# Sixteen-head cross-attention with ReLU projections, masked keys and a residual

A Trainium2 kernel in raw Bass, and a series of changes to it. Each change is traced through the code, then its result is given.

The kernel walks over batches of keys. The tensor engine (PE) projects keys and values into `work_ps`, computes score units for half of the heads and one 128-key tile each, and accumulates value products in `o_ps`; the scalar engine turns score banks into `probs`. The vector engine evacuates `work_ps`, centres the keys by their maximum, masks values by `keep` and normalizes the outputs, while DMAs load keys and replicate them into `k_parts`. Three score slots, a ring of `probs` slots and two parities of `k_parts`, `values` and `query_bd` let batches overlap, and counting semaphores order all of it. Batch 0 is prepared in a prologue that borrows PSUM banks, and a general path recomputes every batch if one fails the check of its score bound or of its kept keys.

## The inputs

The reference program's inputs, by name, type and shape:

~~~text
x: float32 [16, 100, 128]
ctx_1024: float32 [16, 1444, 128]
L0_xattn_Wq: float32 [128, 128]
L0_xattn_bq: float32 [128]
L0_xattn_Wk: float32 [128, 128]
L0_xattn_bk: float32 [128]
L0_xattn_Wv: float32 [128, 128]
L0_xattn_bv: float32 [128]
~~~

## The kernel

This version passes the check below. Parts that the changes do not touch are left out, as marked.

~~~python
from contextlib import ExitStack
import concourse.bass as bass
from concourse import mybir
F32 = mybir.dt.float32
F32R = mybir.dt.float32r
I32 = mybir.dt.int32
ALU = mybir.AluOpType
ACT = mybir.ActivationFunctionType
AX = mybir.AxisListType
P = 128
BANK = 512
SLOTS = 4
HEADS = 16
QUAD = 4
PAIR = 2
VCOLS = 32
SCORE_SLOTS = 3
PROB_SLOTS = 4
LEAD = 2
SHIFT = 40.0
BOUND_LIMIT = 100.0
DEN_FLOOR = 1e-30
WARM_UPS = 9
NEG = float(2 ** 32)
def attention(
    nc: bass.Bass,
    x: bass.AP,
# ... lines 28 to 36 left out
):
    B, SQ, D = x.shape
    SK = ctxT.shape[2]
    DH = D // HEADS
    SCALE = 1.0 / DH ** 0.5
    KT = -(-SK // P)
    SKP = KT * P
    QUADS = HEADS // QUAD
    PAIRS = HEADS // PAIR
    HALVES = 2
    HALF_PAIRS = PAIRS // HALVES
    HALF_QUADS = QUADS // HALVES
    UNITS = KT * HALVES
    QCOLS = QUAD * SQ
    PCOLS = PAIR * SQ
    VW = D + 1
    VGROUP = 3
    VGROUPS = KT // VGROUP
    KCHUNKS = SKP // BANK
    QB = 4
    QGROUPS = B // QB
    assert D == P and DH * QUAD == 32 and VGROUP * VW <= BANK and HALF_PAIRS * VCOLS == P
    assert LEAD * HALF_QUADS == VGROUPS and UNITS % SCORE_SLOTS == 0 and UNITS % PROB_SLOTS == 0 and B % 2 == 0 and B % QB == 0
    assert QB * SQ <= BANK and 2 * QB * SQ <= SK and QGROUPS <= QUADS and QCOLS <= BANK and HALVES * PCOLS <= BANK
    KPIECES = 2
    Q_BANKS = (0, 5, 6, 7)
    K_BANKS = (1, 2, 3)
    V_BANKS = (0, 1, 2, 3)
    Q_SPREAD_BANK = 4
    K_SPREAD_BANKS = (4, 5, 6, 7)
    REPLICAS = SLOTS * QUADS
    Q_HIGH_AT, Q_LOW_AT, K_HIGH_AT, K_LOW_AT, SELECTOR_SLOTS = 0, 2, 6, 7, 11
    ctx = ExitStack()
    with ctx:
        def sb(name, shape, dt=F32):
            return ctx.enter_context(nc.sbuf_tensor(name, shape, dt))
        def sem(name):
            return ctx.enter_context(nc.semaphore(name))
# ... lines 75 to 77 left out
        bq_sb = sb("bq_sb", [P, 1])
        bk_sb = sb("bk_sb", [P, 1])
        bv_sb = sb("bv_sb", [P, D])
        ident = sb("ident", [P, P])
        blockmask = sb("blockmask", [P, QUAD])
        selectors = sb("selectors", [P, QUADS, SELECTOR_SLOTS, 32], F32R)
        shift_sb = sb("shift_sb", [P, 1])
        unused = sb("unused", [P, 1])
        keyT = sb("keyT", [P, 2, SKP])
        queryT = sb("queryT", [P, B * SQ])
        query_rep = sb("query_rep", [P, QUADS, B * SQ], F32R)
        query_bd = sb("query_bd", [P, 2, QUADS, QCOLS], F32R)
        k_raw = sb("k_raw", [P, SKP])
# ... lines 91 to 126 left out
        psum = ctx.enter_context(nc.psum_tensor("psum", [P, SCORE_SLOTS * HALF_QUADS + 2, BANK], F32))
# ... lines 128 to 135 left out
        wk_loaded = sem("wk_loaded")
        wv_loaded = sem("wv_loaded")
        x_loaded = sem("x_loaded")
        first_keys_loaded = [sem(f"first_keys_loaded{c}") for c in range(KCHUNKS)]
        key_loaded = [sem("even_keys_loaded"), sem("odd_keys_loaded")]
        pads_zeroed = sem("pads_zeroed")
        consts_ready = sem("consts_ready")
        ones_ready = sem("ones_ready")
        table_loaded = sem("table_loaded")
        values_zeroed = sem("values_zeroed")
        ident_ready = sem("ident_ready")
        mask_step = sem("mask_step")
        q_projected = sem("q_projected")
# ... lines 149 to 201 left out
        WORKS = KCHUNKS + VGROUPS
        def works_before(b):
            return 0 if isinstance(b, int) and b == 0 else (WORKS + 1) * b - 1
        def pairs_loop(eng, first, last, body):
            with nc.Fori(0, (last - first) // 2, engines=[eng.engine], hint_back_edge=True) as i:
                for k in range(2):
                    body(first + k + 2 * i, (first + k) % 2)
        def general_path(eng, body, after=lambda: None):
            eng.wait_ge(path_chosen, 1)
            passed = eng.value_load(bounded[0:1, 0:1], min_val=0, max_val=B)
            with eng.If(passed < B):
                with nc.Fori(0, B, engines=[eng.engine]) as b:
                    body(b)
                after()
        def row(ap, b):
            return ap[b] if isinstance(b, int) else ap[bass.ds(b, 1)].rearrange("a p n -> (a p) n")
        block = ctx.enter_context(nc.Block())
        @block.sync
        def _(sp):
            def load_keys(b, parity):
                sp.dma_start(keyT[:, parity, 0:SK], row(ctxT, b)).then_inc(key_loaded[parity], 16)
            def replicate(parity, source, slots):
                for t in range(QUADS):
                    for s in slots:
                        sp.dma_start(k_parts[32 * s:32 * s + 32, parity, t, 0:SK].bitcast(F32),
                                     source[32 * t:32 * t + 32, :].bitcast(F32)).then_inc(k_replicated, 16)
            def spread_keys(b, parity):
                sp.wait_ge(k_high_ready, b + 1)
                replicate(parity, k_high, (0, 2))
                sp.wait_ge(k_low_ready, b + 1)
                replicate(parity, k_low, (1, 3))
            def store(b):
                sp.wait_ge(out_ready, b + 1)
                src = out_sb[:, b, :] if isinstance(b, int) else \
                    out_sb[:, bass.ds(b, 1), :].rearrange("q a d -> q (a d)")
                sp.dma_start(row(out, b), src).then_inc(out_stored, 16)
# ... lines 238 to 246 left out
            for ready, count, source, slots in ((q_relued, 2 * QGROUPS, q_high, (0, 1)), (q_split, 3, q_low, (2, 3))):
                sp.wait_ge(ready, count)
                for t in range(QUADS):
                    for n in slots:
                        sp.dma_start(
                            query_rep[32 * n:32 * n + 32, t, :].rearrange("p (g n) -> p g n", n=QB * SQ).bitcast(F32),
                            source[32 * t:32 * t + 32].bitcast(F32)).then_inc(q_replicated, 16)
            def batch(b, parity, more=True, before=True):
                if more:
                    if before:
                        sp.wait_ge(work_free, works_before(b))
                    else:
                        sp.wait_ge(first_evacuated, KCHUNKS + VGROUPS)
                    load_keys(b + 2, parity)
                if before:
                    sp.wait_ge(scores_ready, UNITS * b)
                else:
                    sp.wait_ge(first_q_selected, 1)
                    sp.wait_ge(q_replicated, 16 * REPLICAS)
                spread_keys(b + 1, 1 - parity)
                if before:
                    store(b - 1)
# ... lines 269 to 275 left out
            def general(b):
                sp.dma_start(keyT[:, 0, 0:SK], row(ctxT, b)).then_inc(g_loaded, 16)
                sp.wait_ge(g_out_made, b + 1)
                sp.dma_start(row(out, b), g_out[:]).then_inc(g_stored, 16)
            general_path(sp, general, lambda: sp.wait_ge(g_stored, 16 * B))
        @block.gpsimd
        def _(pool):
            nc.gpsimd.memset(shift_sb[:], SHIFT).then_inc(consts_ready, 1)
            selected = selectors[:].bitcast(F32)
            nc.gpsimd.memset(selected, 0.0).then_inc(selecting, 1)
            pool.wait_ge(selecting, 1)
            for ones_at in (selected[:, :, 0:2], selected[:, :, 4:7], selected[:, :, 8:9], selected[:, :, 10:11]):
                nc.gpsimd.memset(ones_at, 1.0).then_inc(selecting, 1)
            pool.wait_ge(selecting, 5)
            nc.gpsimd.affine_select(out=selectors[:], in_=selected, compare_op=ALU.is_equal, fill=0.0, base=0,
                                    pattern=[[-32, QUADS], [0, SELECTOR_SLOTS], [-1, 32]], channel_multiplier=1
                                    ).then_inc(selecting, 1)
            nc.gpsimd.memset(blockmask[:], 1.0).then_inc(mask_step, 1)
            pool.wait_ge(mask_step, 1)
            for s in range(SLOTS):
                part = blockmask[32 * s:32 * s + 32, :]
                nc.gpsimd.affine_select(out=part, in_=part, compare_op=ALU.is_ge, fill=0.0, base=0,
                                        pattern=[[-DH, QUAD]], channel_multiplier=1).then_inc(mask_step, 1)
            pool.wait_ge(mask_step, 1 + SLOTS)
            for s in range(SLOTS):
                part = blockmask[32 * s:32 * s + 32, :]
                nc.gpsimd.affine_select(out=part, in_=part, compare_op=ALU.is_ge, fill=0.0, base=DH - 1,
                                        pattern=[[DH, QUAD]], channel_multiplier=-1).then_inc(mask_step, 1)
            pool.wait_ge(mask_step, 1 + 2 * SLOTS)
            nc.gpsimd.memset(keyT[:, :, SK:SKP], 0.0).then_inc(pads_zeroed, 1)
            nc.gpsimd.memset(wv_sb[:, D:VW], 1.0).then_inc(pads_zeroed, 1)
            nc.gpsimd.memset(ident[:], 0.0).then_inc(ident_ready, 1)
            pool.wait_ge(ident_ready, 1)
            nc.gpsimd.affine_select(out=ident[:], in_=ident[:], compare_op=ALU.not_equal, fill=1.0, base=0,
                                    pattern=[[-1, P]], channel_multiplier=1).then_inc(ident_ready, 1)
            pool.wait_ge(ident_ready, 2)
            nc.gpsimd.memset(values[:, 0, :, :, PAIR * DH + 1:], 0.0).then_inc(values_zeroed, 1)
            nc.gpsimd.memset(k_parts[:, :, :, SK:SKP].bitcast(F32), 0.0).then_inc(pads_zeroed, 1)
            nc.gpsimd.memset(head_sum[:], 1.0).then_inc(selectors_ready, 1)
            pool.wait_ge(selectors_ready, 1)
            nc.gpsimd.affine_select(out=head_sum[:], in_=head_sum[:], compare_op=ALU.is_ge, fill=0.0, base=0,
                                    pattern=[[-DH, HEADS]], channel_multiplier=1).then_inc(selectors_ready, 1)
            pool.wait_ge(selectors_ready, 2)
            nc.gpsimd.affine_select(out=head_sum[:], in_=head_sum[:], compare_op=ALU.is_ge, fill=0.0,
                                    base=DH - 1, pattern=[[DH, HEADS]], channel_multiplier=-1
                                    ).then_inc(selectors_ready, 1)
            pool.wait_ge(q_projected, QGROUPS)
            nc.gpsimd.memset(values[:, 1, :, :, PAIR * DH + 1:], 0.0).then_inc(values_zeroed, 1)
        @block.scalar
        def _(act):
            act.dma_start(wq_sb[:], Wq).then_inc(wq_loaded, 16)
            act.dma_start(xT_sb[:, 0:QB * SQ].rearrange("p (b q) -> p b q", b=QB), xT[:, 0:QB, :]
                          ).then_inc(first_xT_loaded, 16)
            act.dma_start(bq_sb[:], bq).then_inc(bq_loaded, 16)
            act.dma_start(bk_sb[:], bk).then_inc(bk_loaded, 16)
            act.dma_start(xT_sb[:, QB * SQ:].rearrange("p (b q) -> p b q", q=SQ), xT[:, QB:, :]
                          ).then_inc(xT_loaded, 16)
            def relu_queries(g):
                act.wait_ge(q_projected, g + 1)
                for target in (queryT[:, g * QB * SQ:(g + 1) * QB * SQ], q_high[:, g, :]):
                    nc.scalar.activation(target, psum[:, Q_BANKS[g], 0:QB * SQ], ACT.Relu, bias=bq_sb[:]
                                         ).then_inc(q_relued, 1)
            act.wait_ge(consts_ready, 1)
            nc.scalar.activation(unused[:], shift_sb[:], ACT.Exp).then_inc(table_loaded, 1)
            act.wait_ge(bq_loaded, 16)
            relu_queries(0)
            act.wait_ge(first_q_selected, 1)
            act.wait_ge(mask_step, 1 + 2 * SLOTS)
            for h in range(QUAD):
                nc.scalar.activation(query_bd[:, 0, :, h * SQ:(h + 1) * SQ],
                                     psum[:, Q_SPREAD_BANK, 0:QUADS * SQ].rearrange("p (t q) -> p t q", q=SQ),
                                     ACT.Copy, scale=blockmask[:, h:h + 1]).then_inc(first_q_spread, 1)
            for g in range(1, QGROUPS):
                relu_queries(g)
            for c in range(KCHUNKS):
                end = min((c + 1) * BANK, SK)
                for t in range(QUADS):
                    act.wait_ge(first_k_selected, c * QUADS + t + 1)
                    nc.scalar.activation(k_parts[:, 0, t, c * BANK:end], psum[:, K_SPREAD_BANKS[t], 0:end - c * BANK],
                                         ACT.Copy).then_inc(first_k_spread, 1)
            def batch(b, parity):
                for u in range(UNITS):
                    act.wait_ge(scores_ready, UNITS * b + u + 1)
                    if not isinstance(b, int) or b > 0 or u >= PROB_SLOTS:
                        act.wait_ge(pv_done, UNITS * b + u + 1 - PROB_SLOTS)
                    nc.scalar.activation(probs[:, u % PROB_SLOTS], scores_ps[:, u % SCORE_SLOTS, :, 0:QCOLS],
                                         ACT.Exp, bias=shift_sb[:], scale=SCALE).then_inc(probs_ready, 1)
            batch(0, 0)
            pairs_loop(act, 1, B - 1, batch)
            batch(B - 1, 1)
            def general(b):
                with nc.Fori(0, HEADS, engines=[act.engine]) as h:
                    n = b * HEADS + h
                    act.wait_ge(g_masked, 4 * n + 4)
                    nc.scalar.activation(g_scores[:, 0:SK], g_scores[:, 0:SK], ACT.Exp, bias=g_stat[:, 1:2],
                                         accum_out=g_stat[:, 2:3]).then_inc(g_exped, 1)
            general_path(act, general)
        @block.tensor
        def _(pe):
            def work(index):
                if not isinstance(index, int) or index > 0:
                    pe.wait_ge(work_free, index)
            def project_keys(bank, parity, c, part, parts):
                end = min((c + 1) * BANK, SK)
                step = BANK // parts
                at, to = c * BANK + part * step, min(c * BANK + (part + 1) * step, end)
                return nc.tensor.matmul(bank[:, at - c * BANK:to - c * BANK], wk_sb[:], keyT[:, parity, at:to],
                                        start=True, stop=True)
            def project_values(bank, parity, g, n):
                kt = g * VGROUP + n
                return nc.tensor.matmul(bank[:, n * VW:(n + 1) * VW], keyT[:, parity, kt * P:(kt + 1) * P],
                                        wv_sb[:], start=True, stop=True)
            def transpose_outputs():
                for n in range(HALVES * PAIR):
                    mm = nc.tensor.transpose(work_ps[0:SQ, n * P:(n + 1) * P], o_sb[:, n * SQ:(n + 1) * SQ],
                                             ident[:])
                return mm
            def prepare(b, parity, k, piece, index):
                if k == 0 and piece == 0:
                    pe.wait_ge(key_loaded[parity], 8 * (b - parity) + 16 * parity)
                if piece == 0:
                    work(index)
                if k < KCHUNKS:
                    mm = project_keys(work_ps, parity, k, piece, KPIECES)
                else:
                    mm = project_values(work_ps, parity, k - KCHUNKS, piece)
                if piece == (KPIECES if k < KCHUNKS else VGROUP) - 1:
                    mm.then_inc(work_filled, 1)
            def scores(b, parity, u):
                kt, half = divmod(u, HALVES)
                if u == 0 and isinstance(b, int) and b == 0:
                    pe.wait_ge(first_k_spread, KCHUNKS * QUADS)
                    pe.wait_ge(first_q_spread, QUAD)
                elif u == 0:
                    pe.wait_ge(k_replicated, 16 * REPLICAS * b)
                    pe.wait_ge(qbd_ready, b)
                if not isinstance(b, int) or b > 0 or u >= SCORE_SLOTS:
                    pe.wait_ge(probs_ready, UNITS * b + u + 1 - SCORE_SLOTS)
                for n in range(HALF_QUADS):
                    t = half * HALF_QUADS + n
                    mm = nc.tensor.matmul(scores_ps[:, u % SCORE_SLOTS, n, 0:QCOLS],
                                          k_parts[:, parity, t, kt * P:(kt + 1) * P],
                                          query_bd[:, parity, t, :], start=True, stop=True)
                mm.then_inc(scores_ready, 1)
            def value_products(b, parity, u):
                kt, half = divmod(u, HALVES)
                if u == 0:
                    pe.wait_ge(v_ready, (KT + 1) * (b + 1))
                    if not isinstance(b, int) or b > 0:
                        pe.wait_ge(o_copied, b)
                pe.wait_ge(probs_ready, UNITS * b + u + 1)
                for c in range(HALF_PAIRS):
                    n, off = divmod(c * PCOLS, QCOLS)
                    mm = nc.tensor.matmul(
                        o_ps[c * VCOLS:(c + 1) * VCOLS, half * PCOLS:(half + 1) * PCOLS],
                        values[:, parity, kt, half * HALF_PAIRS + c, :],
                        probs[:, u % PROB_SLOTS, n, off:off + PCOLS],
                        start=(u == 0), stop=(kt == KT - 1), skip_group_check=True)
                mm.then_inc(pv_done, 1)
            OUTPUTS = (-1, 0)
            K, V = 0, KCHUNKS
            SIDE_WORK = (
                ((), ((K, 0), (K, 1)), (), (), ((K + 1, 0), (K + 1, 1))),
                ((), ((K + 2, 0), (K + 2, 1)), (), (), (OUTPUTS,)),
                ((), ((V, 0),), ((V, 1),), ((V, 2),), ()),
                ((), ((V + 1, 0),), ((V + 1, 1),), ((V + 1, 2),), ()),
                ((), ((V + 2, 0),), ((V + 2, 1),), ((V + 2, 2),), ()),
                ((), ((V + 3, 0),), ((V + 3, 1),), ((V + 3, 2),), ()),
            )
            GROUP = UNITS // len(SIDE_WORK)
            assert GROUP * len(SIDE_WORK) == UNITS and GROUP <= PROB_SLOTS and GROUP + 1 == len(SIDE_WORK[0])
            def batch(b, parity, first=False, last=False):
                used = works_before(b)
                def side_work(steps):
                    nonlocal used
                    for step in steps:
                        k, piece = step
                        if step == OUTPUTS:
                            if not first:
                                work(used)
                                pe.wait_ge(o_copied, b)
                                transpose_outputs().then_inc(work_filled, 1)
                                used = used + 1
                        elif not last:
                            prepare(b + 1, 1 - parity, k, piece, used)
                            if piece == (KPIECES if k < KCHUNKS else VGROUP) - 1:
                                used = used + 1
                for group, places in enumerate(SIDE_WORK):
                    side_work(places[0])
                    for n in range(GROUP):
                        u = group * GROUP + n
                        if u + LEAD < UNITS:
                            scores(b, parity, u + LEAD)
                        elif not last:
                            scores(b + 1, 1 - parity, u + LEAD - UNITS)
                        side_work(places[1 + n])
                    if last and group == len(SIDE_WORK) // 2:
                        check_batches(used)
                    for n in range(GROUP):
                        value_products(b, parity, group * GROUP + n)
                return used
            def check_batches(used):
                pe.wait_ge(selectors_ready, 3)
                work(used)
                pe.wait_ge(bound_made, B)
                nc.tensor.matmul(work_ps[0:B, 0:HEADS], bound_terms[:], head_sum[:], start=True, stop=True)
                pe.wait_ge(kept_counted, B)
                nc.tensor.matmul(work_ps[0:B, HEADS:HEADS + 1], kept_keys[:], ones[:, 0:1],
                                 start=True, stop=True).then_inc(checks_summed, 1)
                pe.wait_ge(check_step, 4)
                nc.tensor.matmul(work_ps[0:1, 0:1], batch_checks[:, 3:4], ones[0:B, 0:1],
                                 start=True, stop=True).then_inc(checks_summed, 1)
            def project_queries(g):
                nc.tensor.matmul(psum[:, Q_BANKS[g], 0:QB * SQ], wq_sb[:], xT_sb[:, g * QB * SQ:(g + 1) * QB * SQ],
                                 start=True, stop=True).then_inc(q_projected, 1)
            def select(bank, t, high, low, high_at, low_at):
                nc.tensor.matmul(bank, selectors[:, t, high_at:high_at + SLOTS, :], high, start=True, stop=False)
                return nc.tensor.matmul(bank, selectors[:, t, low_at:low_at + SLOTS, :], low, start=False, stop=True)
            pe.wait_ge(ones_ready, 1)
            for _ in range(WARM_UPS):
                nc.tensor.matmul(psum[:, Q_SPREAD_BANK, 0:P], ones[:], ones[:], start=True, stop=True)
            pe.wait_ge(wq_loaded, 16)
# ... lines 498 to 505 left out
            for t in range(QUADS):
                mm = select(psum[:, Q_SPREAD_BANK, t * SQ:(t + 1) * SQ], t, q_high[:, 0, 0:SQ], q_low[:, 0, 0:SQ],
                            Q_HIGH_AT, Q_LOW_AT)
            mm.then_inc(first_q_selected, 1)
            pe.wait_ge(xT_loaded, 16)
            for g in range(1, QGROUPS):
# ... lines 512 to 515 left out
            for g in range(VGROUPS):
                if g > 0:
                    pe.wait_ge(first_evacuated, g)
                for n in range(VGROUP):
                    mm = project_values(psum[:, V_BANKS[g], :], 0, g, n)
                mm.then_inc(first_projected, 1)
            for c in range(KCHUNKS):
                end = min((c + 1) * BANK, SK)
# ... lines 524 to 527 left out
                for t in range(QUADS):
                    if c > 0:
                        pe.wait_ge(first_k_spread, (c - 1) * QUADS + t + 1)
                    elif t > 0:
                        pe.wait_ge(q_relued, 2 * (t + 1))
                    else:
                        pe.wait_ge(first_q_spread, QUAD)
                    select(psum[:, K_SPREAD_BANKS[t], 0:end - c * BANK], t, k_high[:, c * BANK:end],
                           k_low[:, c * BANK:end], K_HIGH_AT, K_LOW_AT).then_inc(first_k_selected, 1)
            pe.wait_ge(pads_zeroed, 3)
            pe.wait_ge(ident_ready, 2)
            for u in range(LEAD):
                pe.wait_ge(first_evacuated, KCHUNKS + (u + 1) * HALF_QUADS)
                scores(0, 0, u)
            batch(0, 0, first=True)
            pairs_loop(pe, 1, B - 1, batch)
            used = batch(B - 1, 1, last=True)
            pe.wait_ge(path_chosen, 1)
            pe.wait_ge(o_copied, B)
            transpose_outputs().then_inc(work_filled, 1)
            def general(b):
                pe.wait_ge(g_loaded, 16 * (b + 1))
                for c in range(KCHUNKS):
                    nc.tensor.matmul(psum[:, c, :], wk_sb[:], keyT[:, 0, c * BANK:(c + 1) * BANK],
                                     start=True, stop=True)
                    nc.tensor.matmul(psum[:, KCHUNKS + c, :], ones[:], keyT[:, 0, c * BANK:(c + 1) * BANK],
                                     start=True, stop=True).then_inc(g_projected, 1)
                pe.wait_ge(g_keys_made, 3 * (b + 1))
                for kt in range(KT):
                    c, n = divmod(kt, BANK // P)
                    nc.tensor.matmul(psum[:, c, n * P:(n + 1) * P], keyT[:, 0, kt * P:(kt + 1) * P],
                                     wv_sb[:, 0:D], start=True, stop=True).then_inc(g_values_projected, 1)
                with nc.Fori(0, HEADS, engines=[pe.engine]) as h:
                    n = b * HEADS + h
                    pe.wait_ge(g_prepared, 2 * (b + 1))
                    pe.wait_ge(g_query_made, n + 1)
                    for c in range(KCHUNKS):
                        mm = nc.tensor.matmul(psum[0:SQ, c, :], g_query, g_keys[:, c * BANK:(c + 1) * BANK],
                                              start=True, stop=True)
                    mm.then_inc(g_scored, 1)
                    pe.wait_ge(g_exped, n + 1)
                    for kt in range(KT):
                        c, m = divmod(kt, BANK // P)
                        mm = nc.tensor.transpose(psum[:, KCHUNKS + c, m * P:m * P + SQ],
                                                 g_scores[:, kt * P:(kt + 1) * P], ident[0:SQ, 0:SQ])
                    mm.then_inc(g_transposed, 1)
                    pe.wait_ge(g_copied, n + 1)
                    for kt in range(KT):
                        mm = nc.tensor.matmul(work_ps[0:SQ, 0:DH], g_probsT[:, kt, 0:SQ],
                                              g_values[:, kt, bass.ds(h * DH, DH)],
                                              start=(kt == 0), stop=(kt == KT - 1))
                    mm.then_inc(g_summed, 1)
            general_path(pe, general)
        @block.vector
        def _(dve):
            v = nc.vector
            def read_keys(b, k0, before=True):
                for c in range(KCHUNKS):
                    end = min((c + 1) * BANK, SK)
# ... lines 587 to 592 left out
                    v.tensor_scalar(k_raw[:, c * BANK:end], bank[:, 0:end - c * BANK], bk_sb[:], None,
                                    ALU.add, ALU.max, accum_out=k_chunk_max[:, c:c + 1]).then_inc(free, 1)
            def max_keys(b, parity, k0, before=True):
                dve.wait_ge(work_free if before else first_evacuated, k0 + KCHUNKS)
                v.tensor_reduce(k_max[:, parity:parity + 1], k_chunk_max[:], AX.X, ALU.max).then_inc(k_max_ready, 1)
                dve.wait_ge(k_max_ready, 2 * b + 1)
                v.tensor_scalar(k_max[:, parity:parity + 1], k_max[:, parity:parity + 1], 0.0, None, ALU.max
                                ).then_inc(k_max_ready, 1)
                dve.wait_ge(k_max_ready, 2 * b + 2)
            def center_keys(target, parity, done):
                v.tensor_scalar(target[:, 0:SK], k_raw[:, 0:SK], 0.0, k_max[:, parity:parity + 1], ALU.max, ALU.subtract
                                ).then_inc(done, 1)
            def low_keys(done, at=slice(0, SK)):
                v.tensor_tensor(k_low[:, at], k_cent[:, at], k_high[:, at].bitcast(F32), ALU.subtract
                                ).then_inc(done, 1)
            def bound_scores(b, parity):
                at = slice(b, b + 1) if isinstance(b, int) else bass.ds(b, 1)
                v.tensor_tensor(bound_terms[:, at], k_max[:, parity:parity + 1], q_max[:, at], ALU.mult
                                ).then_inc(bound_made, 1)
            def finish_values(b, parity, g, index, before=True):
# ... lines 613 to 616 left out
                work = bank[:, 0:VGROUP * VW].rearrange("p (n w) -> p n w", w=VW)
                v.tensor_scalar(keep[:, rows], work[:, :, D], 0.0, None, ALU.not_equal).then_inc(keep_ready, 1)
                v.tensor_tensor(v_biased[:, g % 2], work[:, :, 0:D],
                                bv_sb[:].unsqueeze(1).to_broadcast([P, VGROUP, D]), ALU.add
                                ).then_inc(free, 1)
                dve.wait_ge(keep_ready, VGROUPS * b + g + 1)
                dve.wait_ge(free, index + 1)
                for n in range(VGROUP):
                    kt = g * VGROUP + n
                    v.tensor_scalar(values[:, parity, kt, :, 0:PAIR * DH],
                                    v_biased[:, g % 2, n].rearrange("p (a w) -> p a w", w=PAIR * DH),
                                    0.0, keep[:, kt:kt + 1], ALU.max, ALU.mult).then_inc(v_ready, 1)
            def finish_keep(b, parity):
                v.tensor_copy(values[:, parity, :, :, PAIR * DH],
                              keep[:].unsqueeze(2).to_broadcast([P, KT, PAIRS])).then_inc(v_ready, 1)
                at = slice(b, b + 1) if isinstance(b, int) else bass.ds(b, 1)
                v.tensor_reduce(kept_keys[:, at], keep[:], AX.X, ALU.add).then_inc(kept_counted, 1)
            def spread_queries(b, parity):
                src = query_rep[:, :, b * SQ:(b + 1) * SQ] if isinstance(b, int) else \
                    query_rep[:, :, bass.ds(b * SQ, SQ)]
# ... lines 637 to 641 left out
                ins.then_inc(qbd_ready, 1)
            def copy_outputs(b):
                dve.wait_ge(pv_done, UNITS * (b + 1))
                v.tensor_copy(o_sb[:], o_ps[:, 0:HALVES * PCOLS]).then_inc(o_copied, 1)
            def finish_outputs(b, index):
                dve.wait_ge(work_filled, index + 1)
                t = work_ps[0:SQ, :].rearrange("q (rj c w) -> q rj c w", c=HALF_PAIRS, w=VCOLS)
                v.tensor_scalar(inv_den[:], t[:, :, :, PAIR * DH], DEN_FLOOR, None, ALU.max).then_inc(den_read, 1)
                dve.wait_ge(den_read, b + 1)
                v.reciprocal(inv_den[:], inv_den[:]).then_inc(den_inverted, 1)
                dve.wait_ge(den_inverted, b + 1)
                o = o_norm[:].rearrange("q (r c j d) -> q r c j d", r=HALVES, c=HALF_PAIRS, j=PAIR)
                t = work_ps[0:SQ, :].rearrange("q (r j c w) -> q r j c w", r=HALVES, j=PAIR, w=VCOLS)
                i = inv_den[:].rearrange("q (r j) c -> q r j c", j=PAIR)
                for j, done in ((0, o_half_normed), (1, work_free)):
                    v.tensor_tensor(o[:, :, :, j, :], t[:, :, j, :, j * DH:(j + 1) * DH],
                                    i[:, :, j, :].unsqueeze(3).to_broadcast([SQ, HALVES, HALF_PAIRS, DH]),
                                    ALU.mult).then_inc(done, 1)
                dve.wait_ge(o_half_normed, b + 1)
                dve.wait_ge(work_free, index + 1)
                at = slice(b, b + 1) if isinstance(b, int) else bass.ds(b, 1)
                v.scalar_tensor_tensor(out=out_sb[:, at, :].rearrange("q a d -> q (a d)"), in0=o_norm[:],
                                       scalar=q_mask[:, at], in1=x_sb[:, at, :].rearrange("q a d -> q (a d)"),
                                       op0=ALU.mult, op1=ALU.add).then_inc(out_ready, 1)
            def batch(b, parity, first=False, last=False):
                used = works_before(b)
                if not first:
                    copy_outputs(b - 1)
                if not last:
                    read_keys(b + 1, used)
                    max_keys(b + 1, 1 - parity, used)
                    if first:
                        dve.wait_ge(first_k_selected, KCHUNKS * QUADS)
                    else:
                        dve.wait_ge(k_replicated, 16 * REPLICAS * b)
                    center_keys(k_high, 1 - parity, k_high_ready)
                    used = used + KCHUNKS
                if not first:
                    finish_outputs(b - 1, used)
                    used = used + 1
                if not last:
                    center_keys(k_cent, 1 - parity, k_cent_ready)
                    if first:
                        dve.wait_ge(values_zeroed, 2)
                    finish_values(b + 1, 1 - parity, 0, used)
                    dve.wait_ge(k_high_ready, b + 2)
                    dve.wait_ge(k_cent_ready, b + 2)
                    low_keys(k_low_ready)
                    finish_values(b + 1, 1 - parity, 1, used + 1)
                    if first:
                        dve.wait_ge(mask_step, 1 + 2 * SLOTS)
                        dve.wait_ge(q_replicated, 16 * REPLICAS)
                    spread_queries(b + 1, 1 - parity)
                    if first:
                        max_queries()
                        bound_scores(b, parity)
                    bound_scores(b + 1, 1 - parity)
                    finish_values(b + 1, 1 - parity, 2, used + 2)
                    if first:
                        mask_queries()
                    finish_values(b + 1, 1 - parity, 3, used + 3)
                    finish_keep(b + 1, 1 - parity)
                    used = used + VGROUPS
                return used
            def mask_queries():
                dve.wait_ge(x_loaded, 16)
                v.tensor_reduce(q_sum[:], x_sb[:], AX.X, ALU.add).then_inc(q_masked, 1)
                dve.wait_ge(q_masked, 2)
                v.tensor_scalar(q_mask[:], q_sum[:], 0.0, None, ALU.not_equal).then_inc(q_masked, 1)
                dve.wait_ge(q_masked, 3)
            def max_queries():
                v.tensor_reduce(q_max[:], queryT[:].rearrange("p (b q) -> p b q", b=B), AX.X, ALU.max
                                ).then_inc(q_masked, 1)
                dve.wait_ge(q_masked, 1)
            def low_queries(groups, at):
                relued = queryT[:].rearrange("p (g n) -> p g n", n=QB * SQ)
                v.tensor_tensor(q_low[:, groups, at], relued[:, groups, at], q_high[:, groups, at].bitcast(F32),
                                ALU.subtract).then_inc(q_split, 1)
            v.memset(ones[:], 1.0).then_inc(ones_ready, 1)
            dve.wait_ge(q_relued, 2)
            low_queries(slice(0, 1), slice(0, SQ))
# ... lines 723 to 734 left out
            dve.wait_ge(wv_loaded, 32)
            dve.wait_ge(values_zeroed, 1)
            for g in range(VGROUPS):
                finish_values(0, 0, g, KCHUNKS + g, False)
# ... lines 739 to 742 left out
            dve.wait_ge(checks_summed, 1)
            v.tensor_reduce(batch_checks[:, 0:1], work_ps[0:B, 0:HEADS], AX.X, ALU.max).then_inc(check_step, 1)
            v.tensor_scalar(batch_checks[:, 2:3], work_ps[0:B, HEADS:HEADS + 1], 0.5, None, ALU.is_ge
                            ).then_inc(check_step, 1)
# ... lines 747 to 752 left out
            dve.wait_ge(checks_summed, 2)
            v.tensor_copy(bounded[:], work_ps[0:1, 0:1]).then_inc(path_chosen, 1)
            copy_outputs(B - 1)
            finish_outputs(B - 1, used)
            def flat(ap, parts=P):
                return ap.rearrange("p (c n) -> p c n", n=BANK)
            def general(b):
                at = bass.ds(b, 1)
                dve.wait_ge(g_projected, KCHUNKS * (b + 1))
                v.tensor_scalar(flat(g_keys[:]), psum[:, 0:KCHUNKS, :], bk_sb[:], 0.0, ALU.add, ALU.max
                                ).then_inc(g_keys_made, 1)
                v.tensor_scalar(flat(g_keep[:]), psum[:, KCHUNKS:2 * KCHUNKS, :], 0.0, None, ALU.not_equal
                                ).then_inc(g_keys_made, 1)
                dve.wait_ge(g_keys_made, 3 * b + 2)
                v.tensor_scalar(g_mask, g_keep[:], -1.0, NEG, ALU.add, ALU.mult).then_inc(g_keys_made, 1)
                dve.wait_ge(g_values_projected, KT * (b + 1))
                for c in range(KCHUNKS):
                    n = BANK // P
                    ins = v.tensor_tensor(g_values[:, c * n:(c + 1) * n, :],
                                          psum[:, c, :].rearrange("p (n w) -> p n w", w=D),
                                          bv_sb[:].unsqueeze(1).to_broadcast([P, n, D]), ALU.add)
                ins.then_inc(g_prepared, 1)
                dve.wait_ge(g_prepared, 2 * b + 1)
                v.tensor_scalar(g_values, g_values, 0.0, None, ALU.max).then_inc(g_prepared, 1)
                with nc.Fori(0, HEADS, engines=[dve.engine]) as h:
                    n = b * HEADS + h
                    dve.wait_ge(g_keys_made, 3 * (b + 1))
                    v.tensor_scalar(g_query, queryT[:, bass.ds(b * SQ, SQ)], head_sum[:, bass.ds(h, 1)], None,
                                    ALU.mult).then_inc(g_query_made, 1)
                    dve.wait_ge(g_scored, n + 1)
                    v.scalar_tensor_tensor(out=flat(g_scores, SQ), in0=psum[0:SQ, 0:KCHUNKS, :], scalar=SCALE,
                                           in1=flat(g_keep[0:SQ, :]), op0=ALU.mult, op1=ALU.mult
                                           ).then_inc(g_masked, 1)
                    dve.wait_ge(g_masked, 4 * n + 1)
                    v.tensor_tensor(g_scores, g_scores, g_mask[0:SQ], ALU.add).then_inc(g_masked, 1)
                    dve.wait_ge(g_masked, 4 * n + 2)
                    v.tensor_reduce(g_stat[:, 0:1], g_scores[:, 0:SK], AX.X, ALU.max).then_inc(g_masked, 1)
                    dve.wait_ge(g_masked, 4 * n + 3)
                    v.memset(g_scores[:, SK:SKP], 0.0)
                    v.tensor_scalar(g_stat[:, 1:2], g_stat[:, 0:1], -1.0, None, ALU.mult).then_inc(g_masked, 1)
                    dve.wait_ge(g_exped, n + 1)
                    v.reciprocal(g_stat[:, 3:4], g_stat[:, 2:3]).then_inc(g_inverted, 1)
                    dve.wait_ge(g_transposed, n + 1)
                    for c in range(KCHUNKS):
                        m = BANK // P
                        ins = v.tensor_copy(g_probsT[:, c * m:(c + 1) * m, 0:SQ],
                                            psum[:, KCHUNKS + c, :].rearrange("p (n q) -> p n q", q=P)[:, :, 0:SQ])
                    ins.then_inc(g_copied, 1)
                    dve.wait_ge(g_summed, n + 1)
                    dve.wait_ge(g_inverted, n + 1)
                    v.tensor_scalar(g_out[:, bass.ds(h * DH, DH)], work_ps[0:SQ, 0:DH], g_stat[:, 3:4], None,
                                    ALU.mult).then_inc(g_head_done, 1)
                dve.wait_ge(g_head_done, HEADS * (b + 1))
                v.scalar_tensor_tensor(out=g_out[:], in0=g_out[:], scalar=q_mask[:, at],
                                       in1=x_sb[:, at, :].rearrange("q a d -> q (a d)"),
                                       op0=ALU.mult, op1=ALU.add).then_inc(g_out_made, 1)
                dve.wait_ge(g_stored, 16 * (b + 1))
            general_path(dve, general)
def kernel(**inputs):
# ... lines 812 to 827 left out
    args = [nc.dram_tensor(f"in_{name}", value.shape, mybir.dt.from_np(value.dtype), kind="ExternalInput").ap()
            for name, value in arrays.items()]
    args.append(nc.dram_tensor("out", a["x"].shape, F32, kind="ExternalOutput").ap())
# ... lines 831 to 834 left out
~~~

## The check

Each version is built for the chip and then run in the instruction-level simulator with its race detector on. The run must end, and the outputs must be finite and agree with the reference within bounds. A version can fail by a data race (a PSUM bank conflict among them), a semaphore race, a deadlock, NaN or inf, wrong values, a read of memory that it has not written, or a refusal by the build. The simulator fills memory that was never written with NaN and refuses most reads of bytes that still belong to an earlier tile.

## Change 1, to the kernel above

~~~diff
--- before.py
+++ after.py
@@ -17,8 +17,7 @@
 SCORE_SLOTS = 3
 PROB_SLOTS = 4
 LEAD = 2
-SHIFT = 40.0
-BOUND_LIMIT = 100.0
+BOUND_LIMIT = 60.0
 DEN_FLOOR = 1e-30
 WARM_UPS = 9
 NEG = float(2 ** 32)
@@ -56,7 +55,8 @@
     QB = 4
     QGROUPS = B // QB
     assert D == P and DH * QUAD == 32 and VGROUP * VW <= BANK and HALF_PAIRS * VCOLS == P
-    assert LEAD * HALF_QUADS == VGROUPS and UNITS % SCORE_SLOTS == 0 and UNITS % PROB_SLOTS == 0 and B % 2 == 0 and B % QB == 0
+    assert UNITS % SCORE_SLOTS == 0 and UNITS % PROB_SLOTS == 0 and B % 2 == 0 and B % QB == 0
+    assert LEAD * HALF_QUADS == VGROUPS
     assert QB * SQ <= BANK and 2 * QB * SQ <= SK and QGROUPS <= QUADS and QCOLS <= BANK and HALVES * PCOLS <= BANK
     KPIECES = 2
     Q_BANKS = (0, 5, 6, 7)
@@ -280,7 +280,6 @@
             general_path(sp, general, lambda: sp.wait_ge(g_stored, 16 * B))
         @block.gpsimd
         def _(pool):
-            nc.gpsimd.memset(shift_sb[:], SHIFT).then_inc(consts_ready, 1)
             selected = selectors[:].bitcast(F32)
             nc.gpsimd.memset(selected, 0.0).then_inc(selecting, 1)
             pool.wait_ge(selecting, 1)
@@ -335,8 +334,8 @@
                 for target in (queryT[:, g * QB * SQ:(g + 1) * QB * SQ], q_high[:, g, :]):
                     nc.scalar.activation(target, psum[:, Q_BANKS[g], 0:QB * SQ], ACT.Relu, bias=bq_sb[:]
                                          ).then_inc(q_relued, 1)
-            act.wait_ge(consts_ready, 1)
-            nc.scalar.activation(unused[:], shift_sb[:], ACT.Exp).then_inc(table_loaded, 1)
+            act.wait_ge(ones_ready, 1)
+            nc.scalar.activation(unused[:], ones[:, 0:1], ACT.Exp).then_inc(table_loaded, 1)
             act.wait_ge(bq_loaded, 16)
             relu_queries(0)
             act.wait_ge(first_q_selected, 1)
@@ -359,7 +358,7 @@
                     if not isinstance(b, int) or b > 0 or u >= PROB_SLOTS:
                         act.wait_ge(pv_done, UNITS * b + u + 1 - PROB_SLOTS)
                     nc.scalar.activation(probs[:, u % PROB_SLOTS], scores_ps[:, u % SCORE_SLOTS, :, 0:QCOLS],
-                                         ACT.Exp, bias=shift_sb[:], scale=SCALE).then_inc(probs_ready, 1)
+                                         ACT.Exp, scale=SCALE).then_inc(probs_ready, 1)
             batch(0, 0)
             pairs_loop(act, 1, B - 1, batch)
             batch(B - 1, 1)
@@ -403,9 +402,12 @@
                     mm.then_inc(work_filled, 1)
             def scores(b, parity, u):
                 kt, half = divmod(u, HALVES)
-                if u == 0 and isinstance(b, int) and b == 0:
-                    pe.wait_ge(first_k_spread, KCHUNKS * QUADS)
-                    pe.wait_ge(first_q_spread, QUAD)
+                if isinstance(b, int) and b == 0:
+                    if u == 0:
+                        pe.wait_ge(first_k_spread, QUADS)
+                        pe.wait_ge(first_q_spread, QUAD)
+                    elif u == LEAD:
+                        pe.wait_ge(first_k_spread, KCHUNKS * QUADS)
                 elif u == 0:
                     pe.wait_ge(k_replicated, 16 * REPLICAS * b)
                     pe.wait_ge(qbd_ready, b)
@@ -471,6 +473,8 @@
                         side_work(places[1 + n])
                     if last and group == len(SIDE_WORK) // 2:
                         check_batches(used)
+                    if last and group == len(SIDE_WORK) // 2 + 1:
+                        count_batches()
                     for n in range(GROUP):
                         value_products(b, parity, group * GROUP + n)
                 return used
@@ -482,12 +486,16 @@
                 pe.wait_ge(kept_counted, B)
                 nc.tensor.matmul(work_ps[0:B, HEADS:HEADS + 1], kept_keys[:], ones[:, 0:1],
                                  start=True, stop=True).then_inc(checks_summed, 1)
+            def count_batches():
                 pe.wait_ge(check_step, 4)
                 nc.tensor.matmul(work_ps[0:1, 0:1], batch_checks[:, 3:4], ones[0:B, 0:1],
                                  start=True, stop=True).then_inc(checks_summed, 1)
             def project_queries(g):
                 nc.tensor.matmul(psum[:, Q_BANKS[g], 0:QB * SQ], wq_sb[:], xT_sb[:, g * QB * SQ:(g + 1) * QB * SQ],
                                  start=True, stop=True).then_inc(q_projected, 1)
+            def first_scores(u):
+                pe.wait_ge(first_evacuated, KCHUNKS + (u + 1) * HALF_QUADS)
+                scores(0, 0, u)
             def select(bank, t, high, low, high_at, low_at):
                 nc.tensor.matmul(bank, selectors[:, t, high_at:high_at + SLOTS, :], high, start=True, stop=False)
                 return nc.tensor.matmul(bank, selectors[:, t, low_at:low_at + SLOTS, :], low, start=False, stop=True)
@@ -534,11 +542,12 @@
                         pe.wait_ge(first_q_spread, QUAD)
                     select(psum[:, K_SPREAD_BANKS[t], 0:end - c * BANK], t, k_high[:, c * BANK:end],
                            k_low[:, c * BANK:end], K_HIGH_AT, K_LOW_AT).then_inc(first_k_selected, 1)
+                if c == KCHUNKS - 2:
+                    first_scores(0)
             pe.wait_ge(pads_zeroed, 3)
             pe.wait_ge(ident_ready, 2)
-            for u in range(LEAD):
-                pe.wait_ge(first_evacuated, KCHUNKS + (u + 1) * HALF_QUADS)
-                scores(0, 0, u)
+            for u in range(1, LEAD):
+                first_scores(u)
             batch(0, 0, first=True)
             pairs_loop(pe, 1, B - 1, batch)
             used = batch(B - 1, 1, last=True)
~~~

The change drops the exponent shift, lowers `BOUND_LIMIT` to 60, issues the first score unit before the last key chunk is selected, narrows its `first_k_spread` wait, and splits out `count_batches`. Two things are to be checked: whether the `first_evacuated` wait inside the chunk loop can be met before the last selects, and whether unshifted `probs` sums stay above `DEN_FLOOR` on the bounded path.

`first_scores(0)` waits for `first_evacuated` at 3 + 2 = 5. `finish_values` gets index `KCHUNKS + g` and waits for `free` at index + 1, so value group g brings count 4 + g, and count 5 needs groups 0 and 1. PE projects all four groups ahead of the chunk loop. The vector engine's wait for all twelve selects stands in `batch` under `first`, past the prologue's `finish_values` calls. Unit 0 also needs `first_k_spread` at 4, which chunk 0's selects feed. Neither wait depends on chunk 2's selects, and unit 2, the first that `batch` issues, still waits for all twelve counts.

`center_keys` gives max(k, 0) minus `k_max`, at most 0, and the queries are relued, so a score lies between minus the head's sum of `bound_terms` and 0. `SCALE` is 1/√8, so a cap of 60 on the raw or the scaled sum keeps exponents in [-60, 0]. One kept key contributes at least e^-60, about 8.8e-27, above 1e-30.

`count_batches` runs in group 4 of six, after `check_batches` in group 3. The last batch puts no side work between them, and `checks_summed` reaches 2.

Verdict: it passes the check.

Result: the version passed the check.

## Change 2, on top of change 1

~~~diff
--- before.py
+++ after.py
@@ -15,9 +15,10 @@
 PAIR = 2
 VCOLS = 32
 SCORE_SLOTS = 3
-PROB_SLOTS = 4
+PROB_SLOTS = 6
 LEAD = 2
-BOUND_LIMIT = 60.0
+SHIFT = 40.0
+BOUND_LIMIT = 100.0
 DEN_FLOOR = 1e-30
 WARM_UPS = 9
 NEG = float(2 ** 32)
@@ -55,8 +56,7 @@
     QB = 4
     QGROUPS = B // QB
     assert D == P and DH * QUAD == 32 and VGROUP * VW <= BANK and HALF_PAIRS * VCOLS == P
-    assert UNITS % SCORE_SLOTS == 0 and UNITS % PROB_SLOTS == 0 and B % 2 == 0 and B % QB == 0
-    assert LEAD * HALF_QUADS == VGROUPS
+    assert LEAD * HALF_QUADS == VGROUPS and UNITS % SCORE_SLOTS == 0 and UNITS % PROB_SLOTS == 0 and B % 2 == 0 and B % QB == 0
     assert QB * SQ <= BANK and 2 * QB * SQ <= SK and QGROUPS <= QUADS and QCOLS <= BANK and HALVES * PCOLS <= BANK
     KPIECES = 2
     Q_BANKS = (0, 5, 6, 7)
@@ -280,6 +280,7 @@
             general_path(sp, general, lambda: sp.wait_ge(g_stored, 16 * B))
         @block.gpsimd
         def _(pool):
+            nc.gpsimd.memset(shift_sb[:], SHIFT).then_inc(consts_ready, 1)
             selected = selectors[:].bitcast(F32)
             nc.gpsimd.memset(selected, 0.0).then_inc(selecting, 1)
             pool.wait_ge(selecting, 1)
@@ -334,8 +335,8 @@
                 for target in (queryT[:, g * QB * SQ:(g + 1) * QB * SQ], q_high[:, g, :]):
                     nc.scalar.activation(target, psum[:, Q_BANKS[g], 0:QB * SQ], ACT.Relu, bias=bq_sb[:]
                                          ).then_inc(q_relued, 1)
-            act.wait_ge(ones_ready, 1)
-            nc.scalar.activation(unused[:], ones[:, 0:1], ACT.Exp).then_inc(table_loaded, 1)
+            act.wait_ge(consts_ready, 1)
+            nc.scalar.activation(unused[:], shift_sb[:], ACT.Exp).then_inc(table_loaded, 1)
             act.wait_ge(bq_loaded, 16)
             relu_queries(0)
             act.wait_ge(first_q_selected, 1)
@@ -358,7 +359,7 @@
                     if not isinstance(b, int) or b > 0 or u >= PROB_SLOTS:
                         act.wait_ge(pv_done, UNITS * b + u + 1 - PROB_SLOTS)
                     nc.scalar.activation(probs[:, u % PROB_SLOTS], scores_ps[:, u % SCORE_SLOTS, :, 0:QCOLS],
-                                         ACT.Exp, scale=SCALE).then_inc(probs_ready, 1)
+                                         ACT.Exp, bias=shift_sb[:], scale=SCALE).then_inc(probs_ready, 1)
             batch(0, 0)
             pairs_loop(act, 1, B - 1, batch)
             batch(B - 1, 1)
@@ -437,12 +438,10 @@
             OUTPUTS = (-1, 0)
             K, V = 0, KCHUNKS
             SIDE_WORK = (
-                ((), ((K, 0), (K, 1)), (), (), ((K + 1, 0), (K + 1, 1))),
-                ((), ((K + 2, 0), (K + 2, 1)), (), (), (OUTPUTS,)),
-                ((), ((V, 0),), ((V, 1),), ((V, 2),), ()),
-                ((), ((V + 1, 0),), ((V + 1, 1),), ((V + 1, 2),), ()),
-                ((), ((V + 2, 0),), ((V + 2, 1),), ((V + 2, 2),), ()),
-                ((), ((V + 3, 0),), ((V + 3, 1),), ((V + 3, 2),), ()),
+                ((), ((K, 0),), ((K, 1),), (), (), (), ((K + 1, 0), (K + 1, 1))),
+                ((), ((K + 2, 0),), ((K + 2, 1),), (), (OUTPUTS,), (), ()),
+                ((), ((V, 0),), ((V, 1),), ((V, 2),), (), (), ((V + 1, 0), (V + 1, 1), (V + 1, 2))),
+                ((), ((V + 2, 0),), ((V + 2, 1),), ((V + 2, 2),), (), (), ((V + 3, 0), (V + 3, 1), (V + 3, 2))),
             )
             GROUP = UNITS // len(SIDE_WORK)
             assert GROUP * len(SIDE_WORK) == UNITS and GROUP <= PROB_SLOTS and GROUP + 1 == len(SIDE_WORK[0])
~~~

The change restores the exponent shift and `BOUND_LIMIT` of 100, raises `PROB_SLOTS` to six, and regroups `SIDE_WORK` into four groups of six units. Two things are to be checked: whether the `probs_ready` and `pv_done` waits let each six-unit group run without a cycle or early slot reuse, and whether `SIDE_WORK` fills `work_ps` in the order in which the vector engine drains it.

`scores` of unit u waits for `probs_ready` at 24b + u - 2, and the exponential of unit u waits for `pv_done` at 24b + u - 5. Group g issues scores 6g+2 to 6g+7, then value products 6g to 6g+5. Score 6g+7 needs the exponential of 6g+4, which needs products through 6g-2, issued in the previous group. Products of 6g+5 need its exponential, which needs products through 6g-1, also issued earlier. No circle closes. `probs[:, u % 6]` is rewritten only after unit u-6 was consumed, and 24 is a multiple of 6, so the ring continues across batches.

PE fills in the order K, K+1, K+2, `OUTPUTS`, V to V+3. The vector engine drains with `read_keys`, `finish_outputs`, then `finish_values` 0 to 3, the same indices; both skip the outputs when `first`. The next batch's unit 0 is issued before V+3, but it needs `k_replicated` and `qbd_ready`, which rest on `low_keys` and `spread_queries`; of the value groups these follow 0 and 1 alone, filled in the third group. `count_batches` falls in group 3 of 0 to 3, so it runs.

Verdict: it passes the check.

Result: the version passed the check.

## Change 3, on top of change 2

~~~diff
--- before.py
+++ after.py
@@ -15,7 +15,7 @@
 PAIR = 2
 VCOLS = 32
 SCORE_SLOTS = 3
-PROB_SLOTS = 6
+PROB_SLOTS = 4
 LEAD = 2
 SHIFT = 40.0
 BOUND_LIMIT = 100.0
@@ -49,6 +49,8 @@
     UNITS = KT * HALVES
     QCOLS = QUAD * SQ
     PCOLS = PAIR * SQ
+    HV = DH + 1
+    USED_VCOLS = PAIR * DH + 1
     VW = D + 1
     VGROUP = 3
     VGROUPS = KT // VGROUP
@@ -320,7 +322,7 @@
                                     base=DH - 1, pattern=[[DH, HEADS]], channel_multiplier=-1
                                     ).then_inc(selectors_ready, 1)
             pool.wait_ge(q_projected, QGROUPS)
-            nc.gpsimd.memset(values[:, 1, :, :, PAIR * DH + 1:], 0.0).then_inc(values_zeroed, 1)
+            nc.gpsimd.memset(values[:, 1, :, :, USED_VCOLS:], 0.0).then_inc(values_zeroed, 1)
         @block.scalar
         def _(act):
             act.dma_start(wq_sb[:], Wq).then_inc(wq_loaded, 16)
@@ -385,10 +387,13 @@
                 kt = g * VGROUP + n
                 return nc.tensor.matmul(bank[:, n * VW:(n + 1) * VW], keyT[:, parity, kt * P:(kt + 1) * P],
                                         wv_sb[:], start=True, stop=True)
-            def transpose_outputs():
+            def turn_outputs():
                 for n in range(HALVES * PAIR):
-                    mm = nc.tensor.transpose(work_ps[0:SQ, n * P:(n + 1) * P], o_sb[:, n * SQ:(n + 1) * SQ],
-                                             ident[:])
+                    own = (n % PAIR) * DH
+                    mm = nc.tensor.matmul(
+                        work_ps[0:SQ, n * HALF_PAIRS * HV:(n + 1) * HALF_PAIRS * HV], o_sb[:, n * SQ:(n + 1) * SQ],
+                        ident[:].rearrange("p (c w) -> p c w", w=VCOLS)[:, :, own:own + HV],
+                        start=True, stop=True)
                 return mm
             def prepare(b, parity, k, piece, index):
                 if k == 0 and piece == 0:
@@ -438,10 +443,12 @@
             OUTPUTS = (-1, 0)
             K, V = 0, KCHUNKS
             SIDE_WORK = (
-                ((), ((K, 0),), ((K, 1),), (), (), (), ((K + 1, 0), (K + 1, 1))),
-                ((), ((K + 2, 0),), ((K + 2, 1),), (), (OUTPUTS,), (), ()),
-                ((), ((V, 0),), ((V, 1),), ((V, 2),), (), (), ((V + 1, 0), (V + 1, 1), (V + 1, 2))),
-                ((), ((V + 2, 0),), ((V + 2, 1),), ((V + 2, 2),), (), (), ((V + 3, 0), (V + 3, 1), (V + 3, 2))),
+                ((), ((K, 0), (K, 1)), (), (), ((K + 1, 0), (K + 1, 1))),
+                ((), ((K + 2, 0), (K + 2, 1)), (), (), (OUTPUTS,)),
+                ((), ((V, 0),), ((V, 1),), ((V, 2),), ()),
+                ((), ((V + 1, 0),), ((V + 1, 1),), ((V + 1, 2),), ()),
+                ((), ((V + 2, 0),), ((V + 2, 1),), ((V + 2, 2),), ()),
+                ((), ((V + 3, 0),), ((V + 3, 1),), ((V + 3, 2),), ()),
             )
             GROUP = UNITS // len(SIDE_WORK)
             assert GROUP * len(SIDE_WORK) == UNITS and GROUP <= PROB_SLOTS and GROUP + 1 == len(SIDE_WORK[0])
@@ -455,7 +462,7 @@
                             if not first:
                                 work(used)
                                 pe.wait_ge(o_copied, b)
-                                transpose_outputs().then_inc(work_filled, 1)
+                                turn_outputs().then_inc(work_filled, 1)
                                 used = used + 1
                         elif not last:
                             prepare(b + 1, 1 - parity, k, piece, used)
@@ -552,7 +559,7 @@
             used = batch(B - 1, 1, last=True)
             pe.wait_ge(path_chosen, 1)
             pe.wait_ge(o_copied, B)
-            transpose_outputs().then_inc(work_filled, 1)
+            turn_outputs().then_inc(work_filled, 1)
             def general(b):
                 pe.wait_ge(g_loaded, 16 * (b + 1))
                 for c in range(KCHUNKS):
@@ -631,11 +638,12 @@
                 dve.wait_ge(free, index + 1)
                 for n in range(VGROUP):
                     kt = g * VGROUP + n
-                    v.tensor_scalar(values[:, parity, kt, :, 0:PAIR * DH],
-                                    v_biased[:, g % 2, n].rearrange("p (a w) -> p a w", w=PAIR * DH),
+                    v.tensor_scalar(values[:, parity, kt, :, 0:PAIR * HV].rearrange(
+                                        "p a (j w) -> p a j w", w=HV)[:, :, :, 0:DH],
+                                    v_biased[:, g % 2, n].rearrange("p (a j w) -> p a j w", j=PAIR, w=DH),
                                     0.0, keep[:, kt:kt + 1], ALU.max, ALU.mult).then_inc(v_ready, 1)
             def finish_keep(b, parity):
-                v.tensor_copy(values[:, parity, :, :, PAIR * DH],
+                v.tensor_copy(values[:, parity, :, :, DH],
                               keep[:].unsqueeze(2).to_broadcast([P, KT, PAIRS])).then_inc(v_ready, 1)
                 at = slice(b, b + 1) if isinstance(b, int) else bass.ds(b, 1)
                 v.tensor_reduce(kept_keys[:, at], keep[:], AX.X, ALU.add).then_inc(kept_counted, 1)
@@ -653,16 +661,19 @@
                 v.tensor_copy(o_sb[:], o_ps[:, 0:HALVES * PCOLS]).then_inc(o_copied, 1)
             def finish_outputs(b, index):
                 dve.wait_ge(work_filled, index + 1)
-                t = work_ps[0:SQ, :].rearrange("q (rj c w) -> q rj c w", c=HALF_PAIRS, w=VCOLS)
-                v.tensor_scalar(inv_den[:], t[:, :, :, PAIR * DH], DEN_FLOOR, None, ALU.max).then_inc(den_read, 1)
+                sums = work_ps[0:SQ, 0:HALVES * PAIR * HALF_PAIRS * HV]
+                dens = sums.rearrange("q (r n) -> q r n", r=HALVES)[:, :, DH:2 * HALF_PAIRS * HV - DH].rearrange(
+                    "q r (j n) -> q r j n", j=PAIR)[:, :, :, ::HV]
+                v.tensor_scalar(inv_den[:].rearrange("q (r j) c -> q r j c", j=PAIR), dens, DEN_FLOOR, None, ALU.max
+                                ).then_inc(den_read, 1)
                 dve.wait_ge(den_read, b + 1)
                 v.reciprocal(inv_den[:], inv_den[:]).then_inc(den_inverted, 1)
                 dve.wait_ge(den_inverted, b + 1)
                 o = o_norm[:].rearrange("q (r c j d) -> q r c j d", r=HALVES, c=HALF_PAIRS, j=PAIR)
-                t = work_ps[0:SQ, :].rearrange("q (r j c w) -> q r j c w", r=HALVES, j=PAIR, w=VCOLS)
+                t = sums.rearrange("q (r j c w) -> q r j c w", r=HALVES, j=PAIR, w=HV)
                 i = inv_den[:].rearrange("q (r j) c -> q r j c", j=PAIR)
                 for j, done in ((0, o_half_normed), (1, work_free)):
-                    v.tensor_tensor(o[:, :, :, j, :], t[:, :, j, :, j * DH:(j + 1) * DH],
+                    v.tensor_tensor(o[:, :, :, j, :], t[:, :, j, :, j:j + DH],
                                     i[:, :, j, :].unsqueeze(3).to_broadcast([SQ, HALVES, HALF_PAIRS, DH]),
                                     ALU.mult).then_inc(done, 1)
                 dve.wait_ge(o_half_normed, b + 1)
~~~

The change returns to four probability slots and six groups, moves the denominator column between a pair's heads, and replaces output transposes with matmuls against identity columns. Two things are to be checked: whether the `dens` slice and `j:j + DH` windows match the columns `turn_outputs` writes, and whether every `values` column, hence every `o_sb` row entering those matmuls, is written and finite.

`HV` is 9. `turn_outputs` writes 36 columns per n, that is nine for each of four pairs c, taken from `o_sb` rows 32c + own onward with own 0 or 8. For j = 0 the nine are head values 0 to 7 and the denominator, row 8; for j = 1 they are row 8 first, then values in rows 9 to 16. The window `j:j + DH` is therefore 0:8 and 1:9. `dens` takes columns 8 to 63 of each half's 72, split into two runs of 28 with step 9: 8, 17, 26, 35 and 36, 45, 54, 63. Those are 9c + 8 and 36 + 9c, the denominators. The four matmuls write disjoint columns; the Trainium skill (PSUM — Partial Sum Buffer) states that a starting matmul clears bits, not data.

In `values`, `finish_values` writes columns 0 to 7 and 9 to 16, `finish_keep` writes column `DH` = 8, and the pool zeroes 17 to 31 for both parities, since `PAIR * DH + 1` and `USED_VCOLS` are both 17. All 32 columns over four pairs give 128 finite `o_sb` rows, so the identity's zeros meet no NaN.

Verdict: it passes the check.

Result: the version passed the check.

## Change 4, to the kernel above

~~~diff
--- before.py
+++ after.py
@@ -403,9 +403,12 @@
                     mm.then_inc(work_filled, 1)
             def scores(b, parity, u):
                 kt, half = divmod(u, HALVES)
-                if u == 0 and isinstance(b, int) and b == 0:
-                    pe.wait_ge(first_k_spread, KCHUNKS * QUADS)
-                    pe.wait_ge(first_q_spread, QUAD)
+                if isinstance(b, int) and b == 0:
+                    if u == 0:
+                        pe.wait_ge(first_k_spread, QUADS)
+                        pe.wait_ge(first_q_spread, QUAD)
+                    elif u == LEAD:
+                        pe.wait_ge(first_k_spread, KCHUNKS * QUADS)
                 elif u == 0:
                     pe.wait_ge(k_replicated, 16 * REPLICAS * b)
                     pe.wait_ge(qbd_ready, b)
~~~

The change lets the first `LEAD` score units of batch 0 wait for only `QUADS` counts of `first_k_spread`, moving the full wait to unit `LEAD`. Two things are to be checked: whether units 0 and 1 read only `k_parts` columns covered by that smaller count, and whether the full wait precedes every write to a bank in `K_SPREAD_BANKS` that the scalar engine may still be reading.

The scalar engine raises `first_k_spread` once per activation, chunk by chunk and, within a chunk, t by t. The Trainium skill (PSUM — Partial Sum Buffer) states that this queue is strict FIFO and that an attached increment fires on completion, so count 4 means that chunk 0, columns 0 to 511, is written for all four t. Units 0 and 1 both have kt = 0: they read columns 0 to 127 for t 0, 1 and t 2, 3. Unit 1 follows unit 0's wait on PE, so the smaller count covers both.

The last selects waited for counts 5 to 8, so the scalar engine may still be copying chunk 2 out of banks 4 to 7. Units 0 and 1 wait for `first_evacuated` at 5 and 7, which frees value banks 0, 1 and then 2, 3 for them; those are other banks. `batch(0, 0, first=True)` has an empty first place, so its first PE work is `scores(0, 0, 2)`. That is u == `LEAD`, and it waits for 12 before its matmuls. The first `work_ps` fill and the value products come later in PE's program order.

Verdict: it passes the check.

Result: the version passed the check.

## Change 5, on top of change 2

~~~diff
--- before.py
+++ after.py
@@ -404,11 +404,9 @@
             def scores(b, parity, u):
                 kt, half = divmod(u, HALVES)
                 if isinstance(b, int) and b == 0:
-                    if u == 0:
-                        pe.wait_ge(first_k_spread, QUADS)
+                    if half == 0 and kt % (BANK // P) == 0:
+                        pe.wait_ge(first_k_spread, QUADS * (kt * P // BANK + 1))
                         pe.wait_ge(first_q_spread, QUAD)
-                    elif u == LEAD:
-                        pe.wait_ge(first_k_spread, KCHUNKS * QUADS)
                 elif u == 0:
                     pe.wait_ge(k_replicated, 16 * REPLICAS * b)
                     pe.wait_ge(qbd_ready, b)
~~~

The change replaces batch 0's two `first_k_spread` waits in `scores` with one wait per key chunk, at the first unit that reads it. Two things are to be checked: whether each wait's count covers all `k_parts` columns read until the next, and whether unit 2 and the first `work_ps` fill are ordered after the scalar engine's last reads of the `K_SPREAD_BANKS` they overwrite.

In batch 0 `half == 0 and kt % (BANK // P) == 0` holds for kt 0, 4 and 8, that is units 0, 8 and 16, with counts 4, 8 and 12. The scalar engine raises `first_k_spread` four times per chunk of at most 512 columns, in chunk order. Units 0 to 7 read columns 0 to 511, units 8 to 15 stop at 1023, and the rest read chunk 2. Every count covers the `k_parts` columns read up to `SK`, and the pads past it are covered by PE's wait for `pads_zeroed`.

Unit 2 is kt = 1, so the condition is false, and `u >= SCORE_SLOTS` is false for 2, so its matmuls carry no wait. PE last waited for `first_k_spread` in chunk 2's selects, at 5 to 8. The scalar copy of chunk 2 out of `K_SPREAD_BANKS[0]`, bank 4, raises count 9. Units 0 and 1 take banks 0 to 3; unit 2's slot starts at bank 4. PE can therefore write bank 4 while that copy reads it, a collision under the Trainium skill (PSUM — Partial Sum Buffer).

The first `work_ps` fill is unordered too, because `work(0)` waits for nothing. It follows unit 2 on PE, so bank 4 is met first.

Verdict: it fails with a data race.

Result: the version failed with a data race.

~~~text
PsumBankConflict: PSUM bank conflict (core 0): PE WRITE(psum) and the earlier Activation READ(psum) both use PSUM bank 4, partitions 0-31, and nothing orders them: the earlier instruction is Activation instruction #27 and engine PE is only synchronized with Activation instructions through #26. Two engines may not access one 2048-byte PSUM bank within the same 32-partition quadrant at the same time, reads included and whether or not their bytes overlap (here partitions 0-127 on Activation and 0-127 on PE): the bank is one single-ported RAM per partition and the hardware does not arbitrate. On trn2 the NEFF runs to completion and NRT reports TRAINIUM_NC_ERROR_TYPE_PSUM_COLLISION (NRT_EXEC_COMPLETED_WITH_ERR, code 1004), a colliding read can return corrupted data and a colliding Activation or DVE write is mostly dropped; measured for every pairing of a PE write, an Activation read or write and a DVE read or write in one block, clean across quadrants and across banks. Order the two with a semaphore wait, or put them on different banks. (neuron-cc's scheduler fences such pairs, in a pass concourse does not run; Tile serializes the accesses to each PSUM bank.)
[cut]
~~~
